# A change to a kernel

A Trainium2 kernel in raw Bass. Each change is traced through the code before it is run; then its result is given, and at the end why.

## The inputs

The reference program's inputs, by name, type and shape:

~~~text
x: float32 [64, 64, 256]
ctx_512: float32 [64, 64, 64]
L0_attn_Wq: float32 [256, 2048]
L0_attn_Wk: float32 [256, 2048]
L0_attn_Wv: float32 [256, 4096]
L0_attn_Wo: float32 [4096, 256]
L0_attn_Wa: float32 [256, 16]
L0_attn_Wb: float32 [256, 16]
L0_attn_qcw: float32 [2048, 4]
L0_attn_qcb: float32 [2048]
L0_attn_kcw: float32 [2048, 4]
L0_attn_kcb: float32 [2048]
L0_attn_vcw: float32 [4096, 4]
L0_attn_vcb: float32 [4096]
L0_ffn_w1: float32 [1024, 256]
L0_ffn_b1: float32 [1024]
L0_ffn_w2: float32 [256, 1024]
L0_ffn_b2: float32 [256]
~~~

## The kernel

This version passes the check below. Parts that the changes do not touch are left out, as marked.

~~~python
from contextlib import ExitStack
import numpy as np
import concourse.bass as bass
from concourse import mybir
ALU = mybir.AluOpType
ACT = mybir.ActivationFunctionType
F32 = mybir.dt.float32
F16 = mybir.dt.float16
AX_X = mybir.AxisListType.X
ds = bass.ds
P = 128
T = 64
E = 256
NB = 64
GT = 512
G = NB * T // GT
NP = GT // P
NH = 16
DK = 128
# ... lines 20 to 22 left out
WS = 64.0
# ... lines 24 to 50 left out
def build(nc, x, ctxT, ctxR, wall, wo, wab, cw, w1, b1, w2, b2, cst, out):
    ctx = ExitStack()
    with ctx:
        def sb(name, shape, dt=F32):
            return ctx.enter_context(nc.sbuf_tensor(name, shape, dt))
        def sem(name):
# ... lines 57 to 63 stand in the diff
        AB32 = sb("AB32", [P, 2, 32])
        ABH = sb("ABH", [P, 2, 32], F16)
        ABL = sb("ABL", [P, 2, 32], F16)
        W1 = sb("W1", [P, 2, F], F16)
        W2 = sb("W2", [P, FB, E], F16)
        B1 = sb("B1", [P, FB])
        B2 = sb("B2", [P, E])
        XP = sb("XP", [P, 2, NP, E])
        XN = sb("XN", [P, 2, NP, E])
        XB = sb("XB", [P, 2, 4, GT + 1], F16)
        XV = sb("XV", [P, 4, GT], F16)
        XK = sb("XK", [P, 4, GT], F16)
# ... lines 76 to 82 left out
        Y = sb("Y", [P, 4, GT])
        KQ = sb("KQ", [P, 2, 2, GT])
        SQ = sb("SQ", [P, GT])
        NEG = sb("NEG", [P, NP, BL])
        U0S = sb("U0S", [P, NP, T])
        M = sb("M", [P, 2, NP, T])
        KN = sb("KN", [P, 2, BL])
# ... lines 90 to 95 left out
        ONES = sb("ONES", [P, BL])
# ... lines 97 to 102 left out
        XHD = dram("XHD", [G, P, 4, GT], F16)
        EQD = dram("EQD", [G, P, NH, 256])
        BED = dram("BED", [P, G * 64])
        PGD = dram("PGD", [NBAT, P, 8, 512])
        QSD = dram("QSD", [NBAT, 8, NP, P])
        ED = dram("ED", [NBAT, P, BL * BL])
        KND = dram("KND", [NBAT, P, BL])
        QND = dram("QND", [NBAT, P, BL])
        X1D = dram("X1D", [G, P, NP, E])
# ... lines 112 to 117 stand in the diff
        LA = XKF[:, 0:512].rearrange("p (n h) -> p n h", h=NH)
        BEA = XKF[:, 512:1024].rearrange("p (g h a) -> p g h a", g=G, a=NP)
        XVF = XV[:, :, :].rearrange("p c t -> p (c t)").bitcast(F32)
        CT = XVF[0:CD, 0:512]
        VT = XVF[:, 512:1024].rearrange("p (b c) -> p b c", c=CD)
        WRAW = [KQ[:, :, :, :].rearrange("p s k t -> p (s k t)"), XP[:, :, :, :].rearrange("p s a e -> p (s a e)")]
        EQB = [scr(4096 * i, 4096).rearrange("p (h a t) -> p h a t", h=NH, a=NP) for i in range(2)]
        RHQ = [V.rearrange("p a (h t) -> p (a h) t", t=T), VW.rearrange("p a (h t) -> p (a h) t", t=T)]
        TERN = Y[:, :, :].rearrange("p b t -> p (b t)")
        GEX = Y[:, 0:2, :].rearrange("p k (n h) -> p k n h", h=NH)
        LTA = Y[:, 2, :].rearrange("p (n h) -> p n h", h=NH)
        LTM = Y[:, 3, :].rearrange("p (n h) -> p n h", h=NH)
# ... lines 130 to 135 left out
        PGV = [scr(4096 + 512 * i, 512).rearrange("p (a k t) -> p a k t", a=NP, k=2) for i in range(2)]
        PGVF = [scr(4096 + 512 * i, 512) for i in range(2)]
        EN = [scr(5120 + 512 * i, 512).rearrange("p (l t) -> p l t", t=T) for i in range(2)]
        T1 = [scr(6144 + 512 * i, 512).rearrange("p (l t) -> p l t", t=T) for i in range(2)]
        EQM = [scr(7168 + 256 * i, 256) for i in range(2)]
        QS = [scr(7680 + 128 * i, 128) for i in range(2)]
        KG = scr(0, 4096).rearrange("p (c b g t) -> p c b g t", c=2, b=8, g=4)
        ES = scr(4096, 2048).rearrange("p (c r g t) -> p c r g t", c=2, r=4, g=4)
        PT = scr(6144, 2048).rearrange("p (r q s) -> p r q s", r=4, q=4)
        H = scr(0, 4096).rearrange("p (f t) -> p f t", f=FB)
        HH = scr(4096, 2048).bitcast(F16).rearrange("p (f t) -> p f t", f=FB)
        HL = scr(6144, 2048).bitcast(F16).rearrange("p (f t) -> p f t", f=FB)
        QT = KQ[:, 0]
        XF = [XB[:, 0, 2 * i:2 * i + 2, 0:GT] for i in range(2)]
        RS = U0S[:, 0, 0:32]
        OB = M[:, 0].rearrange("p a t -> p (a t)").rearrange("p (n d) -> p n d", d=D8)
        ident = CST[:, C_ID:C_ID + 128]
        BANK = [ctx.enter_context(nc.psum_tensor(f"PS{i}", [P, GT], F32)) for i in range(8)]
        PJ = BANK[0:4]
        CH, VWB = BANK[4], BANK[5]
        AC = BANK[6:8]
        psN = CH[:, 0:128].rearrange("p (a t) -> p a t", a=NP)
        psU = CH[:, 128:384].rearrange("p (a t) -> p a t", a=NP)
        psQ = CH[:, 384:512]
# ... lines 160 to 172 stand in the diff
        }
        names += " ".join(owned.values()).split()
        S = {n: sem(n) for n in names}
        LW = [S[f"ld_w{n}"] for n in range(4)]
        def start_counts(eng, who):
            for n in owned[who].split():
# ... lines 179 to 181 left out
        def heads(h, per=1, more=0):
            g, off = h
            return g * (NH * per) + (off * per + more + 1)
# ... lines 185 to 196 left out
        def back(h, n=1):
            return (h[0], h[1] - n)
        def exists(h):
            return h is not None and (not isinstance(h[0], int) or 0 <= h[0] * NH + h[1] < NHEADS)
# ... lines 201 to 215 left out
        def _(sp):
            start_counts(sp, "sync")
            sp.dma_start(XP[:, 0], x[0]).then_inc(S["ld_x0"], 16)
            sp.dma_start(CST[:, :], cst).then_inc(S["ld_const"], 16)
            sp.dma_start(AB32[:, :, :], wab).then_inc(S["ld_const"], 16)
            sp.dma_start(CW[:, :, :], cw).then_inc(S["ld_const"], 16)
            sp.dma_start(B1[:, :], b1).then_inc(S["ld_const"], 16)
            sp.dma_start(B2[:, :], b2).then_inc(S["ld_const"], 16)
            sp.dma_start(XP[:, 1], x[1]).then_inc(S["ld_x1"], 16)
            for n in range(4):
                sp.dma_start(SCR[:, n * 2048:(n + 1) * 2048], wall[0][:, n * 2048:(n + 1) * 2048]).then_inc(LW[n], 16)
            for g in range(G):
                s = g % 2
                sp.wait_ge(S["xl_done"], at(2 * g + 2))
                sp.dma_start(XHD[g], XB[:, s, :, 0:GT]).then_inc(S[f"st_xh{s}"], 16)
                if g + 2 < G:
                    sp.wait_ge(S["ln_step"], at(13 * g + 13))
                    sp.dma_start(XP[:, s], x[g + 2]).then_inc(S[f"ld_x{s}"], 16)
# ... lines 234 to 242 stand in the diff
            sp.dma_start(BED, BEA.rearrange("p g h a -> p (g h a)")).then_inc(S["st_be"], 16)
            for g in range(G):
                s = g % 2
                sp.wait_ge(S["masked"], at(8 * g + 8))
                sp.dma_start(EQD[g].rearrange("p h x -> p (h x)"), scr(4096 * s, 4096)).then_inc(S[f"st_eq{s}"], 16)
            for s in range(2):
# ... lines 249 to 251 left out
            def load_eq(k):
                g, off = k
                s = off % 2
                if after(k, 2):
                    sp.wait_ge(S["pg_done"], heads(back(k), 1))
# ... lines 257 to 264 left out
            def load_xv(v):
# ... lines 266 to 269 left out
                sp.dma_start(XV[:, :, :], XHD[ds(g + off // NH, 1)].rearrange("o p c t -> (o p) c t")).then_inc(S["ld_xv"], 16)
            def load_values(w):
# ... lines 272 to 274 left out
                if off % 8 == 0:
                    kn = (off // 8) % 2
                    if after(w, 8):
                        sp.wait_ge(S["vw_ev"], heads(back(w, 8), 2))
# ... lines 279 to 282 left out
                if off % 2 == 0:
                    u = (off // 2) % 2
                    l0 = 4 * (off % 8)
                    if after(w, 4):
                        sp.wait_ge(S["nu_mm"], heads(back(w, 2)))
                        sp.nop(nofuse=True)
                    for q in range(4):
                        sp.dma_start(EN[u][32 * q:32 * q + 32, :, (q % 2) * 32:(q % 2) * 32 + 32],
                                     ED[b, 32 * q + l0:32 * q + l0 + 8, :].rearrange("o l (j i) -> (o j) l i", j=BL)).then_inc(S[f"ld_en{u}"], 16)
                    if after(w, 4):
                        sp.wait_ge(S["m_done"], heads(back(w, 2)))
                        sp.nop(nofuse=True)
                    for n in range(2):
                        src = QND[b].rearrange("o p i -> (o p i)").rearrange("(l n t) -> n l t", n=2, t=T)[n, l0:l0 + 8, :]
                        sp.dma_start(T1[u][64 * n:64 * n + 64, :, :], src[None, :, :].broadcast_to([T, 8, T])).then_inc(S[f"ld_t{u}"], 16)
                if after(w, 2):
                    sp.wait_ge(S["nu_mm"], heads(back(w, 1)))
                    sp.nop(nofuse=True)
                sp.dma_start(PGVF[s], PGD[b, :, off % 8, :].rearrange("o p x -> (o p) x")).then_inc(S[f"ld_pv{s}"], 16)
            def spill(k):
                g, off = k
                s = off % 2
                sp.wait_ge(S["pg_done"], heads(k, 1, 1))
# ... lines 306 to 351 left out
            def keep(g):
                sp.wait_ge(S["xa_done"], at(g * 2 + 2))
# ... lines 354 to 357 left out
            sp.dma_start(XV[:, :, :], XHD[0]).then_inc(S["ld_xv"], 16)
            load_eq((0, 0))
            load_eq((0, 1))
            def step(v, k):
                ph = k[1] % 8
                if ph == 1 and exists(back(k, 17)):
                    sp.wait_ge(S["st_le"], batches(back(k, 17), 48, 48))
# ... lines 365 to 377 left out
                if exists(back(k, 1)):
                    spill(back(k, 1))
# ... lines 380 to 382 left out
                if ph == 1 and exists(back(k, 8)):
                    load_lanes(back(k, 8))
                if exists(k1) and k1[1] % NH == 0:
                    load_xk(k1)
                if exists(back(k, 2)):
                    spill_q(back(k, 2))
                if ph == 0 and exists(back(k, 16)):
                    store_lanes(back(k, 16))
                if ph == 0 and exists(back(k, 8)):
                    load_beta(back(k, 8))
                if ph == 2 and exists(back(k, 8)):
                    load_query_sums(back(k, 8))
# ... lines 395 to 424 left out
        def _(pool):
            start_counts(pool, "pool")
            nc.gpsimd.memset(VB[:, :, :, :], 0.0).then_inc(S["zeroed"], 1)
            pool.wait_ge(S["zeroed"], 1)
            nc.gpsimd.memset(VB[:, :, :, 8:9], 0.0).then_inc(S["zeroed"], 1)
            pool.wait_ge(S["zeroed"], 2)
            nc.gpsimd.memset(VB[0:64, :, 0, 8:9], 1.0).then_inc(S["zeroed"], 1)
            pool.wait_ge(S["zeroed"], 3)
            nc.gpsimd.memset(VB[64:128, :, 1, 8:9], 1.0).then_inc(S["zeroed"], 1)
            pool.wait_ge(S["zeroed"], 4)
            nc.gpsimd.memset(MHALF[:, :], -0.5).then_inc(S["zeroed"], 1)
            pool.wait_ge(S["zeroed"], 5)
            nc.gpsimd.memset(ONES[:, :], 1.0).then_inc(S["zeroed"], 1)
            pool.wait_ge(S["zeroed"], 6)
            pool.wait_ge(S["ld_const"], 80)
            for g in range(G):
                pool.wait_ge(S["ln_step"], at(g * 13 + 9))
                nc.gpsimd.tensor_tensor(RSTD[:, :], VE[:, :], MHALF[:, 0:NP], ALU.pow).then_inc(S["rstd"], 1)
            pool.wait_ge(S["tern_sum"], 2)
            nc.gpsimd.partition_all_reduce(SMALL[:, 2:4], SMALL[:, 0:2], P, bass.bass_isa.ReduceOp.add).then_inc(S["tern_all"], 1)
            for g in range(G):
                for p in range(NP):
                    for n in range(2):
                        pool.wait_ge(S["dec_exp"], at(8 * g + 2 * p + n + 1))
                        eq = EQB[g % 2][:, 8 * n:8 * n + 8, p, :]
                        nc.gpsimd.tensor_tensor(eq, eq, CST[:, C_MQ:C_MQ + 64][:, None, :].broadcast_to([P, 8, T]), ALU.mult).then_inc(S["masked"], 1)
            def lanes_begin(k):
# ... lines 452 to 465 left out
                nc.gpsimd.tensor_tensor(KNL[:, :], KD[:, :], RI[:, :], ALU.mult).then_inc(S["lane"], 1)
                done(5)
                nc.gpsimd.tensor_tensor(RI[:, :], RI[:, :], RI[:, :], ALU.mult).then_inc(S["lane"], 1)
                done(6)
                nc.gpsimd.tensor_tensor(RI[:, :], RI[:, :], BLN[:, :], ALU.mult).then_inc(S["lane"], 1)
                done(7)
                nc.gpsimd.tensor_tensor(LP, LP, RI[:, :][:, :, None].broadcast_to([P, BL, BL]), ALU.mult).then_inc(S["lane"], 1)
            def lanes_row(k, j):
# ... lines 474 to 476 left out
                nc.gpsimd.tensor_tensor(t, LP[:, j, j + 1:BL][:, :, None].broadcast_to([P, n, m]),
                                        LY[:, j, 0:m][:, None, :].broadcast_to([P, n, m]), ALU.mult).then_inc(S["lane"], 1)
                pool.wait_ge(S["lane"], batches(k, LANE_OPS, 9 + 2 * j))
                nc.gpsimd.tensor_tensor(LY[:, j + 1:BL, 0:m], LY[:, j + 1:BL, 0:m], t, ALU.subtract).then_inc(S["lane"], 1)
            def lanes_end(k):
                pool.wait_ge(S["lane"], batches(k, LANE_OPS, LANE_OPS - 3))
                nc.gpsimd.tensor_tensor(LY, LY, RI[:, :][:, :, None].broadcast_to([P, BL, BL]), ALU.mult).then_inc(S["lane"], 1)
# ... lines 484 to 488 left out
            def squares(k):
                pool.wait_ge(S["silu2"], heads(k, 1, 1))
                pool.wait_ge(S["qs_mm"], heads(k))
                nc.gpsimd.tensor_tensor(SQ[:, :], KQ[:, k[1] % 2, 1, :], KQ[:, k[1] % 2, 1, :], ALU.mult).then_inc(S["sq"], 1)
            def step(v, k):
                ph, kb = k[1] % 8, back(k, 8)
# ... lines 495 to 502 left out
                if exists(back(k, 1)):
                    squares(back(k, 1))
# ... lines 505 to 515 left out
                for n in range(2):
                    pool.wait_ge(S["ln2"], at(g * 26 + 13 * n + 9))
                    nc.gpsimd.tensor_tensor(RSTD[:, :], VE[:, :], MHALF[:, 0:NP], ALU.pow).then_inc(S["rstd2"], 1)
        @block.scalar
        def _(act):
            start_counts(act, "act")
# ... lines 522 to 529 stand in the diff
                    act.wait_ge(S[f"st_xh{s}"], at(16 * (g // 2)))
                    act.wait_ge(S["gate_mm"], at(g - 1))
                for c in range(2):
# ... lines 533 to 538 stand in the diff
            A_.activation(GEX[:, 1], ZG[:, :, 16:32], ACT.Exp, scale=-1.0).then_inc(S["gate_s"], 1)
            act.wait_ge(S["gate_v"], at(3))
            A_.activation(LTA, GEX[:, 0], ACT.Ln).then_inc(S["gate_s"], 1)
            for g in range(G):
# ... lines 543 to 549 stand in the diff
                        A_.activation(EQB[g % 2][:, 8 * n:8 * n + 8, p, :], PJ[2 * (p % 2) + n][:, :].rearrange("p (h t) -> p h t", h=8),
# ... lines 551 to 564 stand in the diff
                    act.wait_ge(S["gr_mm"], heads(back(k)))
                    act.wait_ge(S["sq"], heads(back(k)))
                A_.activation(KQ[:, k[1] % 2, 3 - b, :], Y[:, b, :], ACT.Silu).then_inc(S[f"silu{b}"], 1)
            def values(w, half):
                g, off = w
                kn = (off // 8) % 2
                act.wait_ge(S["vw_mm"], heads(w, 2, half + 1))
                act.wait_ge(S["out_mm"], heads(w))
                act.wait_ge(S[f"ld_kn{kn}"], groups(w, 64, 64))
                for i in range(2):
                    a = 2 * half + i
                    l = 4 * (off % 8) + a
                    ins = A_.activation(VW[:, a, :], VWB[:, E * i:E * i + E], ACT.Copy, scale=KN[:, kn, l:l + 1])
                ins.then_inc(S["vw_ev"], 1)
            def inverse_parts(v):
                act.wait_ge(S["nu_mm"], heads(v, 1, 1))
                act.wait_ge(S["h_mm"], heads(v))
                A_.activation(NEG[:, :, :], psN, ACT.Copy, scale=-1.0)
                A_.activation(U0S[:, :, :], psU, ACT.Copy).then_inc(S["n_ev"], 1)
            def query_sums(k):
                s = k[1] % 2
                act.wait_ge(S["qs_mm"], heads(k, 1, 1))
                act.wait_ge(S[f"st_qs{s}"], pairs(k, 16))
                A_.activation(QS[s], psQ, ACT.Copy).then_inc(S["qs_ev"], 1)
            def step(v, k):
# ... lines 590 to 603 stand in the diff
                    query_sums(kq)
# ... lines 605 to 610 stand in the diff
                    silu_v(v, 1)
                if exists(k):
                    tap(k, 3)
            schedule(act, step)
            def transposed(g, n):
                for c in range(2):
                    act.wait_ge(S["tr2"], at(g * 4 + 2 * n + c + 1))
                    dst = QT[:, c, :] if n == 0 else XB[:, 0, c, 0:GT]
                    A_.activation(dst, PT2[c][:, :], ACT.Copy).then_inc(S["xh2"], 1)
            with act.Fori(0, G) as g:
                transposed(g, 0)
                for p in range(NP):
                    pid = g * NP + p
                    for r in range(4):
                        act.wait_ge(S["sub_done"], at(pid * 4 + r + 1))
                        A_.activation(ES[:, :, r], ES[:, :, r], ACT.Exp, scale=float(D8) ** -0.5).then_inc(S["exp_done"], 1)
                    for r in range(4):
                        act.wait_ge(S["pt_mm"], at(pid * 4 + r + 1))
                        act.wait_ge(S["pv_mm"], at(pid))
                        A_.activation(PT[:, r], PT2[r % 2][:, :].rearrange("p (q s) -> p q s", q=4), ACT.Copy).then_inc(S["pt_done"], 1)
                transposed(g, 1)
                for f in range(FB):
                    act.wait_ge(S["f1_mm"], at(g * FB + f + 1))
                    A_.activation(H[:, f, :], SCB[f % 4][:, :], ACT.Gelu, bias=B1[:, f:f + 1]).then_inc(S["gelu_done"], 1)
        @block.vector
        def _(dve):
            start_counts(dve, "dve")
            V_ = nc.vector
            dve.wait_ge(S["ld_const"], 80)
            V_.tensor_copy(ABH[:, :, :], AB32[:, :, :]).then_inc(S["conv_scaled"], 1)
            cwv = CW[:, :, :].rearrange("p h (b n) -> p (h b) n", n=5)[:, :, 0:4]
            V_.tensor_scalar(cwv, cwv, 1.0 / WS, None, ALU.mult).then_inc(S["conv_scaled"], 1)
            dve.wait_ge(S["conv_scaled"], 2)
            V_.tensor_tensor(ABL[:, :, :], AB32[:, :, :], ABH[:, :, :], ALU.subtract).then_inc(S["conv_scaled"], 1)
            V_.memset(XB[:, :, :, GT:GT + 1], 0.0).then_inc(S["conv_scaled"], 1)
# ... lines 646 to 656 left out
            def norm_apply(done, src, dst):
                for p in range(NP):
                    V_.tensor_scalar(dst[:, p, :], src[:, p, :], MV[:, p, 0:1], RSTD[:, p:p + 1], ALU.subtract, ALU.mult).then_inc(S[done], 1)
            def low_parts(g):
                s = g % 2
                for c in range(2):
                    dve.wait_ge(S["xh_done"], at(2 * g + c + 1))
                    V_.tensor_tensor(XB[:, s, 2 + c, 0:GT], PJ[2 * s + c][:, :], XB[:, s, c, 0:GT], ALU.subtract).then_inc(S["xl_done"], 1)
# ... lines 665 to 670 stand in the diff
                pair_stats("ln_step", 13 * g, XP[:, s])
                norm_stats("ln_step", 13 * g)
                if g:
                    low_parts(g - 1)
                dve.wait_ge(S["rstd"], at(g + 1))
                if g >= 2:
                    dve.wait_ge(S["tr_done"], at(2 * g - 2))
# ... lines 678 to 695 stand in the diff
            V_.reciprocal(BEA.rearrange("p g h a -> p g a h"),
                          GEX[:, 1].rearrange("p (g a) h -> p g a h", a=NP)).then_inc(S["gate_v"], 1)
            dve.wait_ge(S["gate_s"], at(3))
            V_.tensor_tensor(LA, LTM, LTA, ALU.subtract).then_inc(S["gate_v"], 1)
            dve.wait_ge(S["gate_v"], at(5))
            def decay_rows(g, p):
# ... lines 702 to 704 left out
                V_.tensor_tensor(RHQ[p % 2], CST[:, C_UTC:C_UTC + 64][:, None, :].broadcast_to([P, NH, T]),
                                 LA[:, n, :][:, :, None].broadcast_to([P, NH, T]), ALU.mult).then_inc(S["rhq_done"], 1)
            for p in range(NP):
                decay_rows(0, p)
            dve.wait_ge(S["ld_tern"], 32)
            for n in range(2):
                V_.tensor_reduce(SMALL[:, n:n + 1], WRAW[n], AX_X, ALU.add, apply_absolute_value=True).then_inc(S["tern_sum"], 1)
            for p in range(NP):
                decay_rows(1, p)
            dve.wait_ge(S["tern_all"], 1)
            V_.tensor_scalar(SMALL[:, 4:6], SMALL[:, 2:4], 1.0 / (E * F), 1e-8, ALU.mult, ALU.max).then_inc(S["tern_done"], 1)
            dve.wait_ge(S["tern_done"], 1)
            V_.tensor_scalar(SMALL[:, 6:8], SMALL[:, 4:6], -0.5, None, ALU.mult).then_inc(S["tern_done"], 1)
            V_.tensor_scalar(SMALL[:, 0:2], SMALL[:, 4:6], 0.5, None, ALU.mult).then_inc(S["tern_done"], 1)
            dve.wait_ge(S["tern_done"], 3)
            for g in range(2, G):
                for p in range(NP):
                    decay_rows(g, p)
                if g in (3, 5):
                    n = g // 2 - 1
                    dst = (W1[:, :, :].rearrange("p c f -> p (c f)"), W2[:, :, :].rearrange("p f e -> p (f e)"))[n]
                    dve.wait_ge(S["tern_done"], 3 + 2 * n)
                    V_.tensor_scalar(TERN, WRAW[n], SMALL[:, 6 + n:7 + n], None, ALU.is_lt).then_inc(S["tern_done"], 1)
                    dve.wait_ge(S["tern_done"], 4 + 2 * n)
                    V_.scalar_tensor_tensor(dst, WRAW[n], SMALL[:, n:n + 1], TERN, ALU.is_gt, ALU.subtract).then_inc(S["tern_done"], 1)
            dve.wait_ge(S["tern_done"], 7)
# ... lines 731 to 733 left out
            def conv(h, b, m):
                if m == 1:
                    dve.wait_ge(S[f"tap{b}"], heads(h, 1, 1))
                else:
                    dve.wait_ge(S[f"conv{b}"], heads(h, 3, m - 1))
                yv = Y[:, b, :].rearrange("p (n t) -> p n t", t=T)
                pv = PJ[b][:, :].rearrange("p (n t) -> p n t", t=T)
                cw0 = COEF[b]
                V_.scalar_tensor_tensor(yv[:, :, m:T], pv[:, :, 0:T - m], CW[:, h[1] % NH, cw0 + 3 - m:cw0 + 4 - m], yv[:, :, m:T],
                                        ALU.mult, ALU.add).then_inc(S[f"conv{b}"], 1)
            def state_product(v):
                u = (v[1] // 2) % 2
                l0 = 4 * (v[1] % 2)
# ... lines 747 to 753 stand in the diff
                dve.wait_ge(S[f"ld_eq{s}"], pairs(k, 16, 16))
                dve.wait_ge(S[f"st_pg{s}"], pairs(k, 16))
                V_.tensor_tensor(PGK[s].rearrange("p (a k t) -> p a k t", a=NP, k=2), gram,
                                 EQM[s].rearrange("p (a t) -> p a t", a=NP)[:, :, None, :].broadcast_to([P, NP, 2, T]), ALU.mult).then_inc(S["pg_done"], 1)
            def residual(g):
                dve.wait_ge(S["out_mm"], at(g * NH + NH))
                dve.wait_ge(S["ld_xa"], at(g * 16 + 16))
                for n in range(2):
                    xv = XP[:, 0, 2 * n:2 * n + 2, :].rearrange("p a e -> p (a e)")
                    V_.tensor_tensor(xv, AC[n][:, :], xv, ALU.add).then_inc(S["xa_done"], 1)
            def step(v, k):
# ... lines 765 to 784 stand in the diff
                XC = XP[:, par]
                for c in range(2):
                    dve.wait_ge(S["rep_mm"], at(g * 2 + c + 1))
                    for b in range(8):
                        ins = V_.tensor_tensor(KG[:, c, b], SCB[c][:, T * b:T * b + T][:, None, :].broadcast_to([P, 4, T]),
                                               CST[:, C_GM:C_GM + 4][:, :, None].broadcast_to([P, 4, T]), ALU.mult)
                    ins.then_inc(S["kg_done"], 1)
                def layer_norm(n):
# ... lines 793 to 797 left out
                    norm_apply("ln2", XC, XN[:, 0])
                dve.wait_ge(S[f"ld_y{par}"], at(g2 * 16 + 16))
                layer_norm(0)
                def softmax_in(p):
                    pid = g * NP + p
                    for r, src in enumerate(SCB):
# ... lines 804 to 810 left out
                        V_.tensor_tensor(ES[:, :, r], sv, MX[:, r, :].rearrange("p (c g) -> p c g", c=2)[:, :, :, None].broadcast_to([P, 2, 4, T]),
                                         ALU.subtract).then_inc(S["sub_done"], 1)
                def softmax_out(p):
# ... lines 814 to 820 left out
                    V_.tensor_tensor(OB[:, :, :], pv[:, :, 0:8], RS[:, :][:, :, None].broadcast_to([P, 32, D8]), ALU.mult).then_inc(S["ob_done"], 1)
# ... lines 822 to 830 left out
                for c in range(2):
                    dve.wait_ge(S["xh2"], at(g * 4 + c + 3))
                    V_.tensor_tensor(XB[:, 0, 2 + c, 0:GT], PT2[c][:, :], XB[:, 0, c, 0:GT], ALU.subtract).then_inc(S["xl2"], 1)
                for f in range(FB):
# ... lines 835 to 837 left out
                    V_.tensor_tensor(HL[:, f, :], H[:, f, :], HH[:, f, :], ALU.subtract).then_inc(S["hl_done"], 1)
                dve.wait_ge(S["ln2"], at(g * 26 + 26))
                for n in range(2):
                    xv = XC[:, 2 * n:2 * n + 2, :]
                    V_.tensor_tensor(xv, xv, B2[:, :][:, None, :].broadcast_to([P, 2, E]), ALU.add).then_inc(S["b2_done"], 1)
# ... lines 843 to 851 left out
        def _(pe):
            start_counts(pe, "pe")
            mm = nc.tensor.matmul
            pe.wait_ge(S["ld_const"], 80)
            pe.wait_ge(S["conv_scaled"], 4)
            def transposes(g):
                s = g % 2
                pe.wait_ge(S["ln_step"], at(13 * g + 13))
                if g >= 2:
                    pe.wait_ge(S["xl_done"], at(2 * g - 2))
                for c in range(2):
                    for p in range(NP):
                        ins = nc.tensor.transpose(PJ[2 * s + c][:, P * p:P * p + P], XN[:, s, p, P * c:P * c + P], ident)
                    ins.then_inc(S["tr_done"], 1)
            def gates(g):
                s = g % 2
                pe.wait_ge(S["xl_done"], at(2 * g + 2))
                if g >= 2:
                    pe.wait_ge(S["z_done"], at(g - 1))
                for p in range(NP):
                    for n in range(2):
                        k = 0
                        for c in range(2):
                            for xi, wt in ((c, ABH), (2 + c, ABH), (c, ABL)):
                                o = P * p + 1 - n
                                ins = mm(BANK[4 + s][:, 32 * p + 16 * n:32 * p + 16 * n + 16], XB[:, s, xi, o:o + P], wt[:, c, 16 * n:16 * n + 16],
                                         start=(k == 0), stop=(k == 5))
                                k += 1
                ins.then_inc(S["gate_mm"], 1)
# ... lines 881 to 885 left out
            for g in range(G):
                for p in range(NP):
                    n0 = NP * g + p
                    pe.wait_ge(S["rhq_done"], at(n0 + 1))
                    if n0 >= 2:
                        pe.wait_ge(S["dec_exp"], at(2 * n0 - 2))
# ... lines 892 to 899 stand in the diff
                pe.wait_ge(S[loaded], groups(h, 16, 16))
                pe.wait_ge(S[f"conv{b}"], heads(h, 3))
                n = 0
                w0 = (h[1] % NH) * 512 + WCOL[b]
                for c in range(2):
                    for wt, xi in ((WH, c), (WH, 2 + c), (WL, c)):
                        ins = mm(PJ[b][:, :], wt[:, c, w0:w0 + P], xb[:, xi, :], start=(n == 0), stop=(n == 5))
                        n += 1
# ... lines 908 to 920 stand in the diff
                    pe.wait_ge(S["pg_done"], heads(back(k, 1)))
                if v is not None:
                    pe.wait_ge(S["m_done"], heads(v))
            def off_diagonal(v):
                u, s, l0 = (v[1] // 2) % 2, v[1] % 2, 4 * (v[1] % 2)
# ... lines 926 to 928 left out
                for a in range(NP):
                    for n in range(2):
                        r = 64 * n
                        ins = mm(psN[r + 32:r + 64, a, :], PGV[s][r:r + 32, a, 0, 32:64], EN[u][r:r + 32, l0 + a, 0:32],
                                 start=True, stop=True, tile_position=(r, r + 32))
            def query_sums(k):
                pe.wait_ge(S["sq"], heads(k, 1, 1))
                pe.nop(nofuse=True)
                for a in range(NP):
                    ins = mm(psQ[32 * a:32 * a + 32, :], ONES[:, :], SQ[:, P * a:P * a + P], start=True, stop=True, tile_position=(0, 32 * a))
                ins.then_inc(S["qs_mm"], 1)
            def diagonal(v):
                u, s, l0 = (v[1] // 2) % 2, v[1] % 2, 4 * (v[1] % 2)
                for a in range(NP):
                    for n in range(2):
                        b = slice(64 * n, 64 * n + 64)
                        ins = mm(psU[b, a, :], EN[u][b, l0 + a, :], PGV[s][b, a, 1, :], start=(a == 0), stop=False,
                                 tile_position=(64 * n, 64 * n), skip_group_check=True)
                ins.then_inc(S["nu_mm"], 1)
            def correction(v, k):
                pe.wait_ge(S["n_ev"], heads(v, 1, 1))
                if exists(back(k, 2)):
                    pe.wait_ge(S["qs_ev"], heads(back(k, 2), 1, 1))
                pe.nop(nofuse=True)
                for a in range(NP):
                    for n in range(2):
                        lo, hi = 64 * n, 64 * n + 32
                        ins = mm(psU[lo:lo + 32, a, :], NEG[hi:hi + 32, a, :], U0S[hi:hi + 32, a, :], start=False, stop=True,
                                 tile_position=(hi, lo), skip_group_check=True)
                ins.then_inc(S["h_mm"], 1)
            def outputs(w):
                g, off = w
                pe.wait_ge(S["vw_ev"], heads(w, 2, 2))
                pe.wait_ge(S["m_done"], heads(w, 1, 1))
                if off % NH == 0:
                    pe.wait_ge(S["xa_done"], groups(w, 2))
                pe.nop(nofuse=True)
                for a in range(NP):
                    for n in range(2):
                        b = slice(64 * n, 64 * n + 64)
                        ins = mm(AC[a // 2][b, E * (a % 2):E * (a % 2) + E], M[b, off % 2, a, :], VW[b, a, :],
                                 start=(off % NH == 0 and a % 2 == 0), stop=(off % NH == NH - 1), tile_position=(64 * n, 64 * n), skip_group_check=True)
                ins.then_inc(S["out_mm"], 1)
            def grams(v, k):
                kp = back(k)
                if exists(v):
                    pe.wait_ge(S["m_done"], heads(v, 1, 1))
                if exists(back(k, 2)):
                    pe.wait_ge(S["qs_ev"], heads(back(k, 2), 1, 1))
                for b in (2, 3):
                    pe.wait_ge(S[f"silu{b}"], heads(kp, 1, 1))
                s = kp[1] % 2
                for a in range(NP):
                    for n in range(2):
                        c0 = P * a + 64 * n
                        ins = mm(gram[64 * n:64 * n + 64, a], KQ[:, s, 0, c0:c0 + 64], KQ[:, s, :, c0:c0 + 64], start=True, stop=True)
# ... lines 985 to 996 stand in the diff
                if exists(back(k, 2)):
                    query_sums(back(k, 2))
                if exists(v):
# ... lines 1000 to 1010 stand in the diff
                    project(k, 3, XK, "ld_xk")
            schedule(pe, step)
            pe.wait_ge(S["conv0"], at(3 * NHEADS))
            pe.wait_ge(S["conv1"], at(3 * NHEADS))
            pe.wait_ge(S["conv2"], at(3 * NHEADS))
            pe.wait_ge(S["conv3"], at(3 * NHEADS))
            pe.wait_ge(S["m_done"], at(NHEADS))
            pe.wait_ge(S["xa_done"], at(2 * G))
            pe.wait_ge(S["tern_done"], 7)
            def norm_transposes(g, n):
                pe.wait_ge(S["ln2"], at(g * 26 + 13 * n + 13))
                for c in range(2):
                    for p in range(NP):
                        ins = nc.tensor.transpose(PT2[c][:, P * p:P * p + P], XN[:, 0, p, P * c:P * c + P], ident)
                    ins.then_inc(S["tr2"], 1)
            with pe.Fori(0, G) as g:
# ... lines 1027 to 1029 left out
                for c in range(2):
                    mm(SCB[c][:, :], CST[0:64, C_REP + 128 * c:C_REP + 128 * c + 128], CT, start=True, stop=True).then_inc(S["rep_mm"], 1)
# ... lines 1032 to 1035 left out
                def scores(p):
# ... lines 1037 to 1039 left out
                    for c in range(2):
                        for n in range(2):
                            b = 2 * p + n
                            for r, dst in enumerate(SCB):
                                ins = mm(dst[64 * n:64 * n + 64, 256 * c:256 * c + 256], QT[32 * r:32 * r + 32, c, T * b:T * b + T],
                                         KG[32 * r:32 * r + 32, c, b].rearrange("p g t -> p (g t)"), start=True, stop=True, tile_position=(32 * r, 64 * n))
                    ins.then_inc(S["sc_mm"], 1)
                scores(0)
                for p in range(NP):
                    pid = g * NP + p
                    for r in range(4):
# ... lines 1051 to 1055 left out
                        for q in range(4):
                            ins = nc.tensor.transpose(PT2[r % 2][:, P * q:P * q + P], ES[:, q // 2, r, 2 * (q % 2):2 * (q % 2) + 2, :], ident)
                        ins.then_inc(S["pt_mm"], 1)
# ... lines 1059 to 1065 left out
                    for r in range(4):
                        for q in range(4):
                            kv = 4 * (q // 2) + r
                            for n in range(2):
                                b = 2 * p + n
                                col = (2 * kv + q % 2) * 18
                                ins = mm(AC[p % 2][64 * n:64 * n + 64, col:col + 18], PT[:, r, q, 64 * n:64 * n + 64],
                                         VB[:, 8 * b + kv].rearrange("p g d -> p (g d)"), start=True, stop=True)
                    ins.then_inc(S["pv_mm"], 1)
# ... lines 1075 to 1077 left out
                for f in range(FB):
# ... lines 1079 to 1081 left out
                    for c in range(2):
                        for xi in (c, 2 + c):
                            ins = mm(SCB[f % 4][:, :], W1[:, c, P * f:P * f + P], XB[:, 0, xi, 0:GT], start=(k == 0), stop=(k == 3))
                            k += 1
                    ins.then_inc(S["f1_mm"], 1)
                pe.wait_ge(S["nrm_done"], at(g * NP + NP))
                for f in range(FB):
                    pe.wait_ge(S["hl_done"], at(g * FB + f + 1))
                    for p in range(NP):
                        for k, ht in enumerate((HH, HL)):
                            ins = mm(AC[p // 2][:, E * (p % 2):E * (p % 2) + E], ht[:, f, P * p:P * p + P], W2[:, f, :],
                                     start=(f == 0 and k == 0 and p % 2 == 0), stop=(f == FB - 1 and k == 1), skip_group_check=True)
                ins.then_inc(S["f2_mm"], 1)
_NAMES = ["x", "ctxT", "ctxR", "wall", "wo", "wab", "cw", "w1", "b1", "w2", "b2", "cst"]
def kernel(**inp):
# ... lines 1097 to 1101 left out
    x = a["x"].reshape(G, NP, P, E).transpose(0, 2, 1, 3)
# ... lines 1103 to 1105 left out
    wq = a["L0_attn_Wq"].reshape(E, NH, DK)
    wk = a["L0_attn_Wk"].reshape(E, NH, DK)
    wv = a["L0_attn_Wv"].reshape(E, NH, 2 * DK)
    wall = _np.concatenate([wq, wk, wv], axis=2).reshape(2, P, NH * 512)
    wo = a["L0_attn_Wo"].reshape(2 * NH, P, E).transpose(1, 0, 2)
# ... lines 1111 to 1116 left out
    w2 = a["L0_ffn_w2"].T.reshape(FB, P, E).transpose(1, 0, 2).reshape(P, FB * E)
    b1 = a["L0_ffn_b1"].reshape(FB, P).T
    b2 = _np.broadcast_to(a["L0_ffn_b2"][None, :], (P, E))
    vals = dict(x=x, ctxT=ctxT, ctxR=ctxR, wall=wall, wo=wo, wab=wab, cw=cw, w1=w1, b1=b1, w2=w2, b2=b2, cst=constants())
# ... lines 1121 to 1126 left out
    out = nc.dram_tensor("out", (G, P, NP, E), _mybir.dt.float32, kind="ExternalOutput").ap()
# ... lines 1128 to 1130 left out
    return y.transpose(0, 2, 1, 3).reshape(NB, T, E)
~~~

## The check

Each version is built for the chip and then run in the instruction-level simulator with its race detector on. The run must end, and the outputs must be finite and agree with the reference within bounds. A version can fail by a data race, a semaphore race, a deadlock, NaN or inf, wrong values, a read of memory that it has not written, or a refusal by the build. The simulator fills memory that was never written with NaN and refuses most reads of bytes that still belong to an earlier tile. The race detector takes semaphore waits and drains, with what follows from them, as order. Queue order serves between TensorE's matmuls and transposes, except in the row-tile case below; on another engine it does not order a compute instruction's write after an earlier compute instruction's read, whatever the distance. It also counts as data races, when nothing orders them, two engines on one PSUM bank and 32-partition quadrant, reads included; two matmuls from different row tiles of one tiling mode into one bank and quadrant; and two Pool instructions in which different Q7 cores both read or both write the same 16 partitions, the cores being counted from each operand's start partition. A wait on an engine's compute instruction covers its earlier compute instructions. Most reads of SBUF or PSUM bytes last written under another tensor's name are refused, padding included.

## Change 1, to the kernel above

~~~diff
--- before.py
+++ after.py
@@ -57,7 +57,7 @@
             return ctx.enter_context(nc.semaphore(name))
         WH = sb("WH", [P, 2, NH * 512], F16)
         WL = sb("WL", [P, 2, NH * 512], F16)
-        WO = sb("WO", [P, 2 * NH, E])
+        WOS = sb("WOS", [P, 2, 2 * NH, E], F16)
         SCR = sb("SCR", [P, 8192])
         CST = sb("CST", [P, NCST])
         CW = sb("CW", [P, NH, 20])
@@ -112,6 +112,7 @@
         def scr(lo, n):
             return SCR[:, lo:lo + n]
         V = XN[:, 0].rearrange("p a e -> p (a e)").rearrange("p (b t) -> p b t", t=GT)
+        VHL = XN[:, 0].rearrange("p a e -> p (a e)").bitcast(F16).rearrange("p (k b t) -> p k b t", k=2, t=GT)
         VW = XN[:, 1]
         ZG = XV[:, :, :].rearrange("p c t -> p (c t)").bitcast(F32).rearrange("p (n h) -> p n h", h=32)
         XKF = XK[:, :, :].rearrange("p c t -> p (c t)").bitcast(F32)
@@ -160,13 +161,13 @@
         gram = CH[:, :].rearrange("p (a k t) -> p a k t", a=NP, k=2)
         PT2 = BANK[0:2]
         SCB = BANK[2:6]
-        names = "ld_const ld_wo ld_w0 ld_w1 ld_w2 ld_w3 ld_tern w_split w_hi tern_sum tern_all tern_done zeroed conv_scaled".split()
+        names = "ld_const ld_w0 ld_w1 ld_w2 ld_w3 ld_tern w_split w_hi tern_sum tern_all tern_done zeroed conv_scaled".split()
         owned = {
             "sync": """ld_x0 ld_x1 st_xh0 st_xh1 st_eq0 st_eq1 st_be ld_xv ld_xk ld_eq0 ld_eq1 ld_pv0 ld_pv1 ld_en0 ld_en1 ld_t0 ld_t1
                        ld_kn0 ld_kn1 st_pg0 st_pg1 st_qs0 st_qs1 ld_lp ld_bl ld_ql st_le ld_xa st_x1 ld_y0 ld_y1 ld_ctx st_out0 st_out1""",
             "pool": "rstd masked sq lane vb_done rstd2",
             "act": """xh_done gate_s dec_exp tap0 tap1 tap2 tap3 silu0 silu1 silu2 silu3 vw_ev n_ev qs_ev xh2 exp_done pt_done gelu_done""",
-            "dve": """ln_step xl_done z_done gate_v rhq_done conv0 conv1 conv2 conv3 m_done pg_done xa_done
+            "dve": """ln_step xl_done z_done gate_v rhq_done conv0 conv1 conv2 conv3 m_done vl_done pg_done xa_done
                       ln2 xl2 kg_done mx_done sub_done rs_done ob_done nrm_done hh_done hl_done b2_done x3_done zero_e""",
             "pe": """tr_done gate_mm dec_mm proj0 proj1 proj2 proj3 vw_mm nu_mm qs_mm h_mm out_mm gr_mm
                      tr2 rep_mm sc_mm pt_mm pv_mm f1_mm f2_mm""",
@@ -234,9 +235,12 @@
                 if g < 4:
                     sp.wait_ge(S["w_split"], g + 1)
                     sp.dma_start(SCR[:, g * 2048:(g + 1) * 2048], wall[1][:, g * 2048:(g + 1) * 2048]).then_inc(LW[g], 16)
+                if g >= 4:
+                    n = g - 4
+                    sp.wait_ge(S["w_split"], n + 5)
+                    sp.dma_start(SCR[:, n * 2048:(n + 1) * 2048], wo.rearrange("p n e -> p (n e)")[:, n * 2048:(n + 1) * 2048]).then_inc(LW[n], 16)
                 if g == 4:
                     sp.dma_start(WRAW[0], w1).then_inc(S["ld_tern"], 16)
-                    sp.dma_start(WO[:, :, :], wo).then_inc(S["ld_wo"], 16)
             sp.wait_ge(S["ln_step"], at(13 * G))
             sp.dma_start(WRAW[1], w2).then_inc(S["ld_tern"], 16)
             sp.wait_ge(S["gate_v"], at(4))
@@ -522,8 +526,9 @@
             A_ = nc.scalar
             def split(n):
                 act.wait_ge(LW[n % 4], 16 * (n // 4 + 1))
-                A_.activation(WH[:, n // 4, (n % 4) * 2048:(n % 4 + 1) * 2048], SCR[:, (n % 4) * 2048:(n % 4 + 1) * 2048],
-                              ACT.Copy, scale=WS).then_inc(S["w_hi"], 1)
+                lo = (n % 4) * 2048
+                dst = WH[:, n // 4, lo:lo + 2048] if n < 8 else WOS[:, 0].rearrange("p n e -> p (n e)")[:, lo:lo + 2048]
+                A_.activation(dst, SCR[:, lo:lo + 2048], ACT.Copy, scale=WS).then_inc(S["w_hi"], 1)
             for g in range(G):
                 s = g % 2
                 if g >= 2:
@@ -533,6 +538,8 @@
                     act.wait_ge(S["tr_done"], at(2 * g + c + 1))
                     A_.activation(XB[:, s, c, 0:GT], PJ[2 * s + c][:, :], ACT.Copy).then_inc(S["xh_done"], 1)
                 split(g)
+            for n in range(8, 12):
+                split(n)
             act.wait_ge(S["z_done"], at(G))
             act.wait_ge(S["gate_v"], at(2))
             A_.activation(GEX[:, 0], LTA, ACT.Exp, scale=-1.0).then_inc(S["gate_s"], 1)
@@ -543,7 +550,7 @@
                 if g >= 2:
                     act.wait_ge(S[f"st_eq{g % 2}"], at(16 * (g // 2)))
                 else:
-                    act.wait_ge(S["w_split"], 8)
+                    act.wait_ge(S["w_split"], 12)
                 for p in range(NP):
                     for n in range(2):
                         act.wait_ge(S["dec_mm"], at(8 * g + 2 * p + n + 1))
@@ -551,14 +558,18 @@
                                       ACT.Exp).then_inc(S["dec_exp"], 1)
             def tap(h, b):
                 act.wait_ge(S[f"proj{b}"], heads(h, 1, 1))
-                act.wait_ge(S[f"silu{b}"], heads(h))
+                if b < 2:
+                    act.wait_ge(S["vl_done"], heads(h, 2))
+                else:
+                    act.wait_ge(S[f"silu{b}"], heads(h))
                 cw0 = COEF[b]
                 A_.activation(Y[:, b, :], PJ[b][:, :], ACT.Identity, scale=CW[:, h[1] % NH, cw0 + 3:cw0 + 4],
                               bias=CW[:, h[1] % NH, cw0 + 4:cw0 + 5]).then_inc(S[f"tap{b}"], 1)
             def silu_v(v, b):
                 act.wait_ge(S[f"conv{b}"], heads(v, 3, 3))
                 act.wait_ge(S["vw_mm"], heads(v, 2))
-                A_.activation(V[:, b, :], Y[:, b, :], ACT.Silu).then_inc(S[f"silu{b}"], 1)
+                A_.activation(VHL[:, 0, b, :], Y[:, b, :], ACT.Silu)
+                A_.activation(Y[:, b, :], Y[:, b, :], ACT.Silu).then_inc(S[f"silu{b}"], 1)
             def silu_kq(k, b):
                 act.wait_ge(S[f"conv{b}"], heads(k, 3, 3))
                 if after(k, 2):
@@ -590,14 +601,12 @@
                 w, kp, kq = (None if v is None else back(v)), back(k), back(k, 2)
                 if exists(kp):
                     silu_kq(kp, 2)
+                if exists(v):
+                    tap(v, 0)
                 if exists(w):
                     values(w, 0)
-                if exists(v):
-                    tap(v, 0)
                 if exists(kp):
                     silu_kq(kp, 3)
-                if exists(w):
-                    values(w, 1)
                 if exists(v):
                     inverse_parts(v)
                 if exists(kq):
@@ -605,6 +614,8 @@
                 if exists(v):
                     tap(v, 1)
                     silu_v(v, 0)
+                if exists(w):
+                    values(w, 1)
                 if exists(k):
                     tap(k, 2)
                 if exists(v):
@@ -665,6 +676,11 @@
             def gates_in(g):
                 dve.wait_ge(S["gate_mm"], at(g + 1))
                 V_.tensor_copy(ZG[:, NP * g:NP * g + NP, :], BANK[4 + g % 2][:, 0:128].rearrange("p (a n) -> p a n", a=NP)).then_inc(S["z_done"], 1)
+            def split(n):
+                dve.wait_ge(S["w_hi"], n + 1)
+                sl = slice((n % 4) * 2048, (n % 4 + 1) * 2048)
+                hi, lo = (WH[:, n // 4, sl], WL[:, n // 4, sl]) if n < 8 else [WOS[:, k].rearrange("p n e -> p (n e)")[:, sl] for k in range(2)]
+                V_.scalar_tensor_tensor(lo, SCR[:, sl], WS, hi, ALU.mult, ALU.subtract).then_inc(S["w_split"], 1)
             for g in range(G):
                 s = g % 2
                 dve.wait_ge(S[f"ld_x{s}"], at(16 * (g // 2) + 16))
@@ -678,18 +694,15 @@
                 norm_apply("ln_step", XP[:, s], XN[:, s])
                 if g:
                     gates_in(g - 1)
-                    n = g - 1
-                    dve.wait_ge(S["w_hi"], n + 1)
-                    sl = slice((n % 4) * 2048, (n % 4 + 1) * 2048)
-                    V_.scalar_tensor_tensor(WL[:, n // 4, sl], SCR[:, sl], WS, WH[:, n // 4, sl], ALU.mult, ALU.subtract).then_inc(S["w_split"], 1)
+                    split(g - 1)
             low_parts(G - 1)
             gates_in(G - 1)
             dve.wait_ge(S["z_done"], at(G))
             za = ZG[:, :, 0:16]
             V_.scalar_tensor_tensor(LTA, za, -1.0, za, ALU.mult, ALU.max).then_inc(S["gate_v"], 1)
             V_.tensor_scalar(LTM, za, 0.0, None, ALU.min).then_inc(S["gate_v"], 1)
-            dve.wait_ge(S["w_hi"], 8)
-            V_.scalar_tensor_tensor(WL[:, 1, 6144:8192], SCR[:, 6144:8192], WS, WH[:, 1, 6144:8192], ALU.mult, ALU.subtract).then_inc(S["w_split"], 1)
+            for n in range(7, 12):
+                split(n)
             dve.wait_ge(S["gate_s"], at(2))
             V_.tensor_scalar(GEX, GEX, 1.0, None, ALU.add).then_inc(S["gate_v"], 1)
             dve.wait_ge(S["gate_v"], at(3))
@@ -747,7 +760,11 @@
                 dve.wait_ge(S["h_mm"], heads(v, 1, 1))
                 dve.wait_ge(S[f"ld_t{u}"], quads(v, 32, 32))
                 dve.wait_ge(S["out_mm"], heads(back(v)) if after(v, 2) else at(0))
-                V_.tensor_tensor(M[:, v[1] % 2], psU, T1[u][:, l0:l0 + 4, :], ALU.mult).then_inc(S["m_done"], 1)
+                V_.scalar_tensor_tensor(M[:, v[1] % 2], psU, 1.0 / WS, T1[u][:, l0:l0 + 4, :], ALU.mult, ALU.mult).then_inc(S["m_done"], 1)
+            def low_values(v, b):
+                dve.wait_ge(S[f"silu{b}"], heads(v, 1, 1))
+                dve.wait_ge(S["vw_mm"], heads(v, 2))
+                V_.tensor_tensor(VHL[:, 1, b, :], Y[:, b, :], VHL[:, 0, b, :], ALU.subtract).then_inc(S["vl_done"], 1)
             def decayed_grams(k):
                 s = k[1] % 2
                 dve.wait_ge(S["gr_mm"], heads(k, 1, 1))
@@ -765,20 +782,24 @@
                 if exists(v):
                     if v[1] % NH == 1 and after(v, NH):
                         residual(v[0] + (v[1] // NH - 1))
+                if exists(back(k)):
+                    for m in (1, 2, 3):
+                        conv(back(k), 3, m)
+                if exists(v):
                     for m in (1, 2, 3):
                         conv(v, 0, m)
                     conv(v, 1, 1)
                     conv(v, 1, 2)
                     state_product(v)
                     conv(v, 1, 3)
+                    low_values(v, 0)
                 if exists(k):
                     for m in (1, 2, 3):
                         conv(k, 2, m)
+                if exists(v):
+                    low_values(v, 1)
                 if exists(back(k)):
                     decayed_grams(back(k))
-                if exists(k):
-                    for m in (1, 2, 3):
-                        conv(k, 3, m)
             schedule(dve, step)
             residual(G - 1)
             def group(g, g2, par):
@@ -892,8 +913,7 @@
                     for n in range(2):
                         mm(PJ[2 * (p % 2) + n][:, :], CST[:, C_LE:C_LE + 128], RHQ[p % 2][:, 8 * n:8 * n + 8, :].rearrange("p a t -> p (a t)"),
                            start=True, stop=True).then_inc(S["dec_mm"], 1)
-            pe.wait_ge(S["w_split"], 8)
-            pe.wait_ge(S["ld_wo"], 16)
+            pe.wait_ge(S["w_split"], 12)
             pe.wait_ge(S["zeroed"], 6)
             pe.wait_ge(S["dec_exp"], at(8 * G))
             def project(h, b, xb, loaded):
@@ -908,13 +928,16 @@
                 ins.then_inc(S[f"proj{b}"], 1)
             def values(w, half):
                 if half == 0:
-                    pe.wait_ge(S["silu0"], heads(w, 1, 1))
-                    pe.wait_ge(S["silu1"], heads(w, 1, 1))
+                    pe.wait_ge(S["vl_done"], heads(w, 2, 2))
                 pe.wait_ge(S["vw_ev"], heads(w, 2, half))
                 for i in range(2):
                     a = 2 * half + i
+                    t = 0
                     for n in range(2):
-                        ins = mm(VWB[:, E * i:E * i + E], V[:, n, P * a:P * a + P], WO[:, 2 * (w[1] % NH) + n, :], start=(n == 0), stop=(n == 1))
+                        for vk, wk in ((0, 0), (0, 1), (1, 0)):
+                            ins = mm(VWB[:, E * i:E * i + E], VHL[:, vk, n, P * a:P * a + P], WOS[:, wk, 2 * (w[1] % NH) + n, :],
+                                     start=(t == 0), stop=(t == 5))
+                            t += 1
                 ins.then_inc(S["vw_mm"], 1)
             def chain_free(v, k):
                 if exists(back(k, 2)):
@@ -985,12 +1008,10 @@
                 ins.then_inc(S["gr_mm"], 1)
             def step(v, k):
                 w = None if v is None else back(v)
+                if exists(v):
+                    project(v, 0, XV, "ld_xv")
                 if exists(w):
                     values(w, 0)
-                if exists(v):
-                    project(v, 0, XV, "ld_xv")
-                if exists(w):
-                    values(w, 1)
                 chain_free(v, k)
                 if exists(v):
                     off_diagonal(v)
@@ -1000,11 +1021,13 @@
                     diagonal(v)
                     project(v, 1, XV, "ld_xv")
                 if exists(w):
-                    outputs(w)
+                    values(w, 1)
                 if exists(v):
                     correction(v, k)
                 if exists(k):
                     project(k, 2, XK, "ld_xk")
+                if exists(w):
+                    outputs(w)
                 if exists(back(k)):
                     grams(v, k)
                 if exists(k):
~~~

### Trace

1. The hunks, in diff order:
   - Buffers: `WO` (F32) becomes `WOS` `[P, 2, 32, 256]` F16. `VHL` is an F16 view of `XN[:, 0]`.
   - Names: `ld_wo` is dropped; `vl_done` joins the DVE counters.
   - SP: `g >= 4` loads four `wo` pieces into `SCR`, counted on `LW[n]`.
   - ACT: `split` covers n = 0..11; the decay stage waits `w_split` 12; `tap` for b < 2 waits `vl_done`; `silu_v` makes two activations, one into `VHL[:, 0]` and one in place on `Y`; `values` and `tap` move in `step`.
   - DVE: `split(n)` as a helper, called for 7..11 after the loop; `M` gains a factor 1/WS; new `low_values`; `conv(·, 3, ·)` moves to the next step.
   - PE: `values` takes three F16 products per n; the halves of `values` and `outputs` move.

2. Space and shapes. `WO` held 32·256·4 = 32768 bytes per partition; `WOS` holds 2·32·256·2 = 32768. `XN[:, 0]` is 4·256·4 = 4096 bytes, so 2048 F16 = 2·2·512. Sizes match, and the view keeps the name `XN`.

3. Do the `wo` loads overwrite pieces still in use? At g = 4, n = 0, SP waits `w_split` 5, which is `split(4)`, the last reader of `SCR` piece 0 from `wall[1]`. That DVE instruction waited `w_hi` 5, so the ACT read is done too. `LW[0]` then runs 16, 32, 48, and `split(8)` waits 16·(8 // 4 + 1) = 48. At g = 7, SP waits `w_split` 8, and `split(11)` waits 48 on `LW[3]`. Each load follows both readers.

4. Can the setup stall? SP at g = 4 waits `split(4)`, which DVE issues in its g = 5 trip. That trip needs `x[5]`, issued by SP at g = 3. At g = 5, `x[7]` is issued ahead of the wait for `w_split` 6. At g = 7, `w_split` 8 comes from DVE `split(7)` after its loop, needing only ACT's `w_hi` 8. ACT's `split(8)`..`split(11)` need no gate value; DVE increments `gate_v` to 2 before its own `split(7)`..`split(11)`. The chain ends.

5. Is `SCR` free for `EQB`? ACT waits `w_split` 12 for g < 2, so all twelve pieces have been read. PE also waits `w_split` 12 before the heads, covering both planes of `WOS`: the DVE low part follows the ACT high part. Removing `ld_wo` loses nothing, as `WO` has no reader left.

6. Do the numbers survive? `VWB` holds 64 times the old product. `M` is multiplied by 1.0 / 64, and `outputs` multiplies M by VW, so the factor cancels. The omitted low×low term is of order 2^-22. `t == 0` starts and `t == 5` stops the six matmuls. The F16 operands agree in type. In `state_product` one input is PSUM and the other SBUF, which VectorE allows.

7. Could the new step order deadlock? Take a middle v, with w = v − 1:
   - PE `values(w, 0)` needs `vl_done` of w, produced in the previous DVE step.
   - ACT `values(w, 0)` then increments `vw_ev`; PE `values(w, 1)` follows `project(v, 1)` and needs that increment.
   - ACT `silu_v(v, 0)` waits `vw_mm` through both halves of w. ACT has issued `inverse_parts(v)` and `tap(v, 1)` before it, so PE is not held.
   - PE `correction` needs `n_ev`, already given; `outputs(w)` needs ACT `values(w, 1)`, which follows `silu_v(v, 0)`.
   - DVE starts with `conv(k − 1, 3)`, fed by the `tap(k, 3)` that closed the previous ACT step.

   No cycle shows.

8. `VHL` across engines. `low_values` waits `silu{b}` of v before reading `Y` and `VHL[:, 0]`, and `vw_mm` before overwriting the low plane PE read. `silu_v` overwrites the high plane after `vw_mm`; PE `values(w)` itself waited `vl_done`, so the DVE read is ordered through that chain. `tap` on Y[:, 0] and Y[:, 1] waits `vl_done` with `heads(h, 2)`, both increments of every earlier head, so DVE's read of `Y` precedes the rewrite.

9. `Y` within ACT. The new lines are `A_.activation(VHL[:, 0, b, :], Y[:, b, :], ACT.Silu)` followed at once by `A_.activation(Y[:, b, :], Y[:, b, :], ACT.Silu).then_inc(...)`. The first reads all 512 columns of `Y[:, b, :]`; the second writes the same bytes. Is anything between them? The first carries no `then_inc`, and there is no wait or drain. The waits on `conv{b}` and `vw_mm` stand before both, so neither separates them. The increment on the second comes after its own write.

10. Does ACT's queue order close this? The check says that off TensorE, queue order does not order a write after an earlier read, whatever the distance. The Trainium skill does call ScalarE's queue strict FIFO, but its VectorE page warns that the pipeline order between consecutive instructions is not a data fence, with a ScalarE accumulator case measured stale. The old code treated the hazard the same way: `tap` waited `silu{b}`, an increment by ACT itself, before ACT rewrote the `Y` it had read. In the old `silu_v`, `Y` was only read. So the pair is an unordered read and write of SBUF, met at head 0 with b = 0.

11. Remaining places. An in-place instruction alone is harmless: its own read and write are one instruction. `VWB` between PE halves is guarded by `vw_ev`; PJ[3] is guarded by `conv3` before `project(k, 3)`. `outputs` keeps its `vw_ev` and `m_done` waits.

12. Weighing. Loads, counts, scaling and step order hold. One fault stands, on every schedule: the in-place Silu overwrites `Y[:, b, :]` with no order after the preceding activation's read. It would arise at the first `silu_v(v, 0)`, long before outputs are compared; the values themselves would probably be right. The forecast is a data race.

Verdict before the run: it fails with a data race (chance of passing: 6 in 100).

### Result

The version passed the check. It also gave the right result on a Trainium2 chip.

## Why change 1 passed

A near version failed with a data race:

~~~text
RaceCondition: Single-core race (core 0)
READ(WH) without proper synchronization with prior op WRITE(WH) which is Activation instruction #26, but this READ is only synchronized with Activation instructions through #25.
Prior Instruction I-3617 : ACT Activation wait:S[ld_w3]>=32 out=[dt.float16@WH_set+14336:[[16384, 128], [1, 2048]]] in=[dt.float32@SCR_set+6144:[[8192, 128], [1, 2048]], 0, 64, 0] func=ActivationFunctionType.Copy  update:S[w_hi]++1
[cut]
~~~

From that version to this one:

~~~diff
--- before.py
+++ after.py
@@ -539,7 +539,6 @@
                     A_.activation(XB[:, s, c, 0:GT], PJ[2 * s + c][:, :], ACT.Copy).then_inc(S["xh_done"], 1)
                 split(g)
-                if g >= 6:
-                    split(2 * g - 4)
-                    split(2 * g - 3)
+            for n in range(8, 12):
+                split(n)
             act.wait_ge(S["z_done"], at(G))
             act.wait_ge(S["gate_v"], at(2))
~~~

The fragile place is the shared counter `w_hi`. DVE's `split(n)` waits `dve.wait_ge(S["w_hi"], n + 1)` and then reads `WH` or `WOS`. That is right only if ACT's own `split(n)` is among its first n + 1 increments. ACT runs `split(g)` for g = 0..7 and then `for n in range(8, 12): split(n)`, so the order is 0..11 and the counts match.

The near version called `split(2 * g - 4)` and `split(2 * g - 3)` inside the trips g = 6 and 7. Its ACT order was 0..6, 8, 9, 7, 10, 11. Increment 8 came from `split(8)`, so DVE's wait for 8 could pass before `split(7)` wrote. The message names that write: `WH_set+14336` is 8192 + 6144, source `SCR_set+6144`, wait `S[ld_w3]>=32`. Counting three activations per trip plus the extras, `split(7)` is #26. The order through #25 likely comes from `xh_done`, since #25 is the last `XB` copy.

The deciding rule comes from the code: a count on one engine's counter proves that engine's write done only if the write comes no later than the counted increment in the engine's issue order. The message confirms it.

The in-place Silu pair was not refused. No message says why; likely the second activation's own read of `Y` stands as the latest one. The version also ran right on the chip, and the ScalarE queue is strict FIFO by the PSUM page.

The trace in hindsight. Step 10 went wrong, and step 12 rested on it. It made `A_.activation(Y[:, b, :], Y[:, b, :], ACT.Silu)` a certain race with the activation before it. The check's wording supports a suspicion, but the step assumed that it covers a write whose own instruction reads the same bytes. The printed code could have lowered the certainty: both activations read the same range in the same order, and the second rewrites it in place.

The support in step 10 was also misapplied. The VectorE page's stale cases are a read after a write, the ScalarE accumulator case among them, not a write after a read. The example of `tap` waiting on `silu` differs too: `tap` does not read `Y`.

Step 3 matched `w_hi` 5 to `split(4)`, and step 5 said that the low part follows the high part. Neither listed ACT's whole order 0..11 against DVE's waits 1..12, the place where the near version broke. The remaining counts in steps 2 to 5 recount correctly.

To carry over. When producer calls sharing one counting semaphore are added or moved, list the producer's issue order and match each increment to the consumer's threshold. Do not call a write-after-read pair certain from a rule on read-after-write.
